# Two top-2 mixture-of-experts layers around a time-mix attention layer

A Trainium2 kernel in raw Bass, and a series of changes to it. Each change is traced through the code, then its result is given.

The kernel runs six expert passes, two for each of three groups of units, over 106 tiles of 256 rows; each tile takes two halves. SP loads row tiles and stores results, Pool scatters rows to expert order and gathers them back by indirect DMA, the tensor engine does transposes and matmuls into PSUM, and the scalar and vector engines evacuate, normalise, route and combine. `make_plan` places the side work (normalisation, routing and the time-mix layer) between halves under cost limits and buffer holds, and every engine walks the same PLAN. The residual stays in `xres` in SBUF, and `up_w` and `qkv_w` are split into two fp16 parts before the halves begin. Counted semaphores order all of it, with many wait values computed by `count` from positions in PLAN.

## The inputs

The reference program's inputs, by name, type and shape:

~~~text
L0_attn_x: float32 [8, 512, 128]
L0_attn_time_mix_k: float32 [1, 1, 128]
L0_attn_time_mix_v: float32 [1, 1, 128]
L0_attn_time_mix_r: float32 [1, 1, 128]
L0_attn_time_decay: float32 [128]
L0_attn_time_first: float32 [128]
L0_attn_Wk: float32 [128, 128]
L0_attn_Wv: float32 [128, 128]
L0_attn_Wr: float32 [128, 128]
L0_attn_Wo: float32 [128, 128]
L0_ffn_gate_w: float32 [128, 8]
L0_ffn_w1: float32 [8, 128, 512]
L0_ffn_w3: float32 [8, 128, 512]
L0_ffn_w2: float32 [8, 512, 128]
~~~

## The kernel

This version passes the check below. Parts that the changes do not touch are left out, as marked.

~~~python
from collections import Counter
from contextlib import ExitStack
import concourse.bass as bass
from concourse import mybir
ALU = mybir.AluOpType
ACT = mybir.ActivationFunctionType
AX = mybir.AxisListType
F32 = mybir.dt.float32
F16 = mybir.dt.float16
BF16 = mybir.dt.bfloat16
I32 = mybir.dt.int32
U8 = mybir.dt.uint8
P = 128
B, S, D = 8, 512, 128
E, F, TOPK = 8, 512, 2
FC = F // P
JU = S // P
UNITS = (3, 3, 2)
GROUPS = len(UNITS)
U0 = tuple(sum(UNITS[:g]) for g in range(GROUPS))
UG = max(UNITS)
JG = UG * JU
T = 256
TH = T // P
NT = tuple((u * S * TOPK + E * (T - 1)) // T for u in UNITS)
RUNS = 2 * GROUPS
START = tuple(sum(NT[q % GROUPS] for q in range(r)) for r in range(RUNS + 1))
TILES = START[RUNS]
HALVES = 2 * TILES
EPS = 1e-5
WS = 64.0
MAGIC = 0x5F3759DF
NEG = -1e30
BIG = 3e38
WRING = 4
SLOTS = 2
RING = 2 * SLOTS
LOOPED = 148
NORM = [("stats", 0), ("rsqrt", 1), ("norm", 2), ("hi", 3), ("lo", 4), ("turn", 4), ("xnT", 5), ("logits", 6),
        ("keep", 7)]
MIX = [("combine", 0), ("mstats", 1), ("mrsqrt", 2), ("mnorm", 3), ("hi_m", 4), ("lo_m", 5), ("turn_m", 6),
       ("xT", 7), ("pk", 8), ("k", 9), ("pv", 9), ("v", 10), ("pr", 10), ("peak", 10), ("gaps", 11), ("r", 11),
       ("exps", 12), ("exps2", 12), ("sum_a", 14), ("sum_b", 15), ("weigh", 16), ("total", 17), ("divide", 18),
       ("divide2", 19), ("att", 20), ("out", 21), ("add", 22)]
CHOOSE = [("pick", 0), ("pick2", 1), ("count", 2), ("place", 3), ("place2", 4), ("scatter", 5), ("tiles", 5)]
ATT = [step for step, _ in MIX].index("att") + 1
HOLDS = [("turn", "A", "xnT"), ("turn_m", "A", "xT"), ("pv", "A", "v"), ("out", "A", "add"), ("count", "A", "place2"),
         ("logits", "B", "keep"), ("pk", "B", "k"), ("pr", "B", "r"), ("count", "B", "place"),
         ("norm", "xn", "lo"), ("mnorm", "xn", "lo_m"), ("xnT", "xnT", "keep"), ("pick", "routing", "tiles"),
         ("peak", "gaps", "exps2"), ("exps", "exps", "total"), ("sum_a", "sums", "att")]
COST = {"dve": {"combine": 1.5, "stats": 1.2, "mstats": 1.2, "rsqrt": 1.5, "mrsqrt": 1.5, "norm": 1.3, "mnorm": 1.3,
                "lo": 0.6, "lo_m": 0.6, "peak": 1.2, "gaps": 1.4, "sum_a": 1.2, "sum_b": 1.2, "weigh": 1.2,
                "total": 1.2, "divide": 1.5, "divide2": 1.7, "att": 1.5, "add": 0.6, "pick": 1.3, "pick2": 1.3,
                "place": 2.2, "place2": 1.2, "tiles": 1.7},
        "act": {"hi": 0.5, "hi_m": 0.5, "xnT": 0.5, "keep": 0.2, "xT": 1.0, "k": 0.5, "v": 0.5, "r": 0.5,
                "exps": 1.7, "exps2": 1.7, "count": 2.6}}
ROOM = {"dve": 2.9, "act": 4}
def make_plan():
    chains = []
    def chain(steps, run, b, first, follows=()):
        chains.append((steps, run, b, first, list(follows), []))
        return chains[-1]
    def route(run, normed):
        chain(CHOOSE, run, 0, 0, normed)
    for run in range(1, GROUPS):
        route(run, [chain(NORM, run, b, 0) for b in range(UNITS[run])])
    for g in range(GROUPS):
        stored = 2 * START[g + 1] + 2
        mixed = [chain(MIX, g, b, stored + 3 + 4 * b) for b in range(UNITS[g])]
        route(GROUPS + g, [chain(NORM, GROUPS + g, b, 0, [mixed[b]]) for b in range(UNITS[g])])
    for g in range(GROUPS - 1):
        stored = 2 * START[GROUPS + g + 1] + 2
        for b in range(UNITS[g]):
            chain([("combine", 0), ("write", 3)], GROUPS + g, b, stored + 3 + 4 * b)
    first = range(UNITS[0])
    plan = [(-1, "stats", 0, b) for b in first] + [(-1, "rsqrt", 0, 0)]
    for b in first:
        plan += [(-1, step, 0, b) for step, _ in NORM[2:]]
    plan += [(-1, step, 0, 0) for step, _ in CHOOSE]
    held = {}
    for half in range(HALVES):
        load = Counter()
        for g in range(RUNS - 1):
            if half == 2 * START[g + 1] + 2:
                plan += [(half, "gather", g, b) for b in range(UNITS[g % GROUPS])]
        for k, (steps, run, b, start, follows, done) in enumerate(chains):
            lane = [c for c in chains[:k] if c[0] is steps]
            while len(done) < len(steps):
                step, at = steps[len(done)]
                due = done[-1] + at - steps[len(done) - 1][1] if done else start
                takes = [what for name, what, _ in HOLDS if name == step]
                frees = [what for _, what, name in HOLDS if name == step]
                if (half < due or any(len(c[5]) <= len(done) for c in lane[-1:])
                        or any(len(c[5]) < len(c[0]) or c[5][-1] >= half for c in follows)
                        or any(held.get(what) is not None for what in takes if what not in frees)
                        or step == "xT" and any(c[5] and len(c[5]) < ATT for c in lane[:-1])
                        or step == "keep" and any(len(c[5]) < 2 or c[5][1] >= half for c in chains
                                                  if c[0] is CHOOSE and c[1] < run)
                        or any(load[eng] and load[eng] + COST[eng].get(step, 0) > ROOM[eng] for eng in COST
                               if step in COST[eng])):
                    break
                for what in frees:
                    held[what] = None
                for what in takes:
                    held[what] = k
                for eng in COST:
                    load[eng] += COST[eng].get(step, 0)
                done.append(half)
                plan.append((half, step, run, b))
    assert all(len(c[5]) == len(c[0]) for c in chains)
    last = [(HALVES, step, RUNS - 1, b) for step in ("gather", "combine", "write") for b in range(UNITS[-1])]
    return plan + last
PLAN = make_plan()
def count(steps, upto):
    order = [p[1:] for p in PLAN if p[1] in steps]
    return order.index(upto) + 1
def wait(eng, sem, value):
    if not isinstance(value, int) or value > 0:
        eng.wait_ge(sem, value)
def in_order(eng, half, step, halves, before_halves=None):
    for _, name, run, b in (p for p in PLAN if p[0] < 0):
        step(name, run, b)
# ... lines 123 to 130 left out
    for stop in stops:
# ... lines 132 to 136 left out
        for _, name, run, b in (p for p in PLAN if LOOPED <= p[0] < HALVES and -(-p[0] // RING) * RING == stop):
            step(name, run, b)
def last_steps(step):
    for _, name, run, b in (p for p in PLAN if p[0] == HALVES):
        step(name, run, b)
def macaron_kernel(nc, x, channel_vecs, att_w, gate, w1, w3, w2, out):
    with ExitStack() as ctx:
        def sb(name, shape, dt=F32):
            return ctx.enter_context(nc.sbuf_tensor(name, shape, dt))
        def ps(name, shape, dt=F32):
            return ctx.enter_context(nc.psum_tensor(name, shape, dt))
        def sem(name):
            return ctx.enter_context(nc.semaphore(name))
        rows_in = [nc.dram_tensor(f"rows_in{g}", (NT[g] * T, 2 * D), F16, kind="Internal").ap() for g in range(GROUPS)]
        rows_out = [nc.dram_tensor(f"rows_out{g}", (NT[g] * T, D), F32, kind="Internal").ap() for g in range(GROUPS)]
# ... lines 152 to 162 left out
        wfull = sb("wfull", [P, S])
        ident = sb("ident", [P, P])
        ident16 = sb("ident16", [P, P], F16)
        upper = sb("upper", [P, P], BF16)
        ones16 = sb("ones16", [P, P], BF16)
        zrow = sb("zrow", [P, 2 * D], F16)
        e_desc = sb("e_desc", [P, JG, E])
        t_iota = sb("t_iota", [P, max(NT), E])
        stats = sb("stats", [P, JU, 6])
        mv = sb("mv", [P, B, JU, 2])
        var = sb("var", [P, B, JU])
        bits = sb("bits", [P, B, JU], I32)
        rstd = sb("rstd", [P, B, JU])
        nwt = sb("nwt", [P, B, JU])
        xn = sb("xn", [P, 2, JU, D])
        parts = sb("parts", [P, B * JU, 2 * D], F16)
        xnT = sb("xnT", [P, S])
        logit = sb("logit", [P, JG, E])
        rt = [sb(f"rt{i}", [P, JG, E]) for i in range(3)]
        pick = [sb(f"pick{i}", [P, JG, E]) for i in range(2)]
        mx = [sb(f"mx{i}", [P, JG]) for i in range(2)]
        kx = sb("kx", [P, JG])
        chosen = sb("chosen", [P, JG, E], BF16)
# ... lines 186 to 188 left out
        ne = sb("ne", [P, 6, E])
        nei = sb("nei", [P, E], I32)
        tcmp = sb("tcmp", [P, max(NT), E])
        teid = sb("teid", [P, TILES + 1])
# ... lines 193 to 249 left out
        s_slots = sem("slots_made")
        s_routed = sem("routed")
        s_scat = [sem(f"scattered{g}") for g in range(GROUPS)]
        s_rin = [sem(f"tile_in{i}") for i in range(SLOTS)]
        s_turn = sem("tile_turned")
        s_rT = sem("tile_copied")
        s_up = sem("up_done")
        s_sil = sem("silu_done")
        s_h = sem("h_made")
        s_y = sem("down_done")
        s_yrow = sem("y_copied")
        s_yst = [sem(f"y_stored{i}") for i in range(SLOTS)]
        s_gat = [sem(f"gathered{b}") for b in range(UG)]
        s_comb = sem("combined")
        s_min = sem("minmax_made")
        s_exp = sem("exps_made")
        s_sums = sem("sums_made")
        s_att = sem("att_made")
        s_out = sem("out_stored")
        block = ctx.enter_context(nc.Block())
        A_STEPS = ("turn", "turn_m", "pv", "out", "count")
        B_STEPS = ("logits", "pk", "pr", "count")
        NORMS = ("norm", "mnorm")
        SPLITS = {"norm": "hi", "mnorm": "hi_m"}
        def units(run, b):
            u = U0[run % GROUPS] + b
            return u, slice(u * JU, (u + 1) * JU)
        def tile_of(n, k):
            return (n - k) // 2 + k // 2, k // 2
        def xn_slot(name, run, b):
            return (count(NORMS, (name, run, b)) - 1) % 2
        @block.sync
        def _(sp):
            xv = x.rearrange("b (j p) d -> p (b j) d", p=P)
            ov = out.rearrange("b (j p) d -> p (b j) d", p=P)
            for u in range(UNITS[0]):
                sp.dma_start(xres[:, u * JU:(u + 1) * JU, :], xv[:, u * JU:(u + 1) * JU, :]).then_inc(s_x[0], 16)
            sp.dma_start(gate_w[:], gate).then_inc(s_small, 16)
            sp.dma_start(vecs[:], channel_vecs).then_inc(s_small, 16)
            sp.dma_start(att_raw[:], att_w).then_inc(s_small, 16)
            def fill(g):
                sp.dma_start(rows_in[g].rearrange("(p r) c -> p r c", p=P),
                             zrow[:, None, :].to_broadcast([P, NT[g] * TH, 2 * D])).then_inc(s_fill[g], 16)
            sp.wait_ge(s_zrow, 1)
            fill(0)
            def stage(k, e):
                for n, a in enumerate((w1, w3)):
                    sp.dma_start(stage_w[:, n, k, :], a[bass.ds(e, 1), :, :].rearrange("e d f -> d (e f)")
                                 ).then_inc(s_stage[k], 16)
            for k in range(WRING):
                stage(k, k)
            sp.dma_start(down_w[:], w2.rearrange("e (c p) d -> p e c d", p=P)).then_inc(s_w2, 16)
            for g in range(1, GROUPS):
                js = slice(U0[g] * JU, (U0[g] + UNITS[g]) * JU)
                sp.dma_start(xres[:, js, :], xv[:, js, :]).then_inc(s_x[g], 16)
                fill(g)
            for e in range(WRING, E):
                sp.wait_ge(s_uplo, e - WRING + 1)
                stage(e % WRING, e)
            def rows(tensors, t):
                run = max(r for r in range(RUNS) if START[r] <= t)
                i = t - START[run]
                return tensors[run % GROUPS][i * T:(i + 1) * T, :].rearrange("(h p) c -> p h c", p=P)
            def load(t):
                if t in START:
                    run = START.index(t)
                    sp.wait_ge(s_scat[run % GROUPS], 16 * TOPK * JU * UNITS[run % GROUPS] * (run // GROUPS + 1))
                wait(sp, s_turn, t - SLOTS + 1)
                sp.dma_start(rin[:, t % SLOTS, :, :], rows(rows_in, t)).then_inc(s_rin[t % SLOTS], 16)
            def store(t):
                sp.wait_ge(s_yrow, t + 1)
                sp.dma_start(rows(rows_out, t), yrow[:, t % SLOTS, :, :]).then_inc(s_yst[t % SLOTS], 16)
            def step(name, run, b):
                if name == "write":
                    u, js = units(run, b)
                    sp.wait_ge(s_comb, count(("combine",), ("combine", run, b)))
                    sp.dma_start(ov[:, js, :], xres[:, js, :]).then_inc(s_out, 16)
            for t in range(SLOTS):
                load(t)
            for t in range(TILES + 1):
                if t + SLOTS < TILES:
                    load(t + SLOTS)
                if t >= 1:
                    store(t - 1)
                for _, name, run, b in (p for p in PLAN if p[0] in (2 * t, 2 * t + 1)):
                    step(name, run, b)
            sp.wait_ge(s_out, 16 * B)
        @block.gpsimd
        def _(pool):
            pool.memset(ident[:], 0.0).then_inc(s_const, 1)
            pool.memset(upper[:], 0.0).then_inc(s_const, 1)
            pool.wait_ge(s_const, 2)
            pool.affine_select(out=ident[:], in_=ident[:], compare_op=ALU.not_equal, fill=1.0, base=0,
                               pattern=[[-1, P]], channel_multiplier=1).then_inc(s_const, 1)
            pool.affine_select(out=upper[:], in_=upper[:], compare_op=ALU.is_ge, fill=1.0, base=0,
                               pattern=[[-1, P]], channel_multiplier=1).then_inc(s_const, 1)
            pool.wait_ge(s_const, 4)
            pool.tensor_copy(ident16[:], ident[:]).then_inc(s_const, 1)
            pool.iota(e_desc[:], [[0, JG], [-1, E]], E, 0, allow_small_or_imprecise_dtypes=True).then_inc(s_const, 1)
            pool.iota(t_iota[:], [[1, max(NT)], [0, E]], 0, 0, allow_small_or_imprecise_dtypes=True).then_inc(s_const, 1)
            for _, name, run, b in PLAN:
                g = run % GROUPS
                if name == "scatter":
                    pool.wait_ge(s_slots, run + 1)
                    pool.wait_ge(s_lo, max(count(("lo", "lo_m"), ("lo", run, i)) for i in range(UNITS[g])))
                    if run < GROUPS:
                        pool.wait_ge(s_fill[g], 16)
                    for j in range(U0[g] * JU, (U0[g] + UNITS[g]) * JU):
                        for c in range(TOPK):
                            pool.indirect_dma_start(
                                rows_in[g][:], bass.IndirectOffsetOnAxis(ap=slot[:, c, j:j + 1], axis=0),
                                parts[:, j, :], None).then_inc(s_scat[g], 16)
                if name == "gather":
                    if b == 0:
                        for k in range(SLOTS):
                            pool.wait_ge(s_yst[k], 16 * len(range(k, START[run + 1], SLOTS)))
                    before = [p[1:] for p in PLAN if p[1] == "gather" and p[3] == b]
                    if before.index((name, run, b)):
                        _, last_run, _ = before[before.index((name, run, b)) - 1]
                        pool.wait_ge(s_comb, count(("combine",), ("combine", last_run, b)))
                    for j in range(JU):
                        for c in range(TOPK):
                            pool.indirect_dma_start(
                                yg[:, b, c, j, :], None, rows_out[g][:],
                                bass.IndirectOffsetOnAxis(ap=slot[:, c, (U0[g] + b) * JU + j:(U0[g] + b) * JU + j + 1], axis=0)
                            ).then_inc(s_gat[b], 16)
        @block.scalar
        def _(act):
            act.wait_ge(s_small, 16 * 3)
            act.activation(wdec[:, 0:1], vecs[:, 3:4], ACT.Exp).then_inc(s_wexp, 1)
            def split_weights():
                with act.Fori(0, E // WRING) as i:
                    for k in range(WRING):
                        act.wait_ge(s_stage[k], 32 * i + 32)
                        act.activation(up_w[:, bass.ds(i * WRING + k, 1), 0::2, :].rearrange("p e a f -> p (e a) f"),
                                       stage_w[:, :, k, :], ACT.Copy, scale=WS).then_inc(s_uphi, 1)
                act.wait_ge(s_qf, 1)
                act.activation(qkv_w[:, :, 0, :], qkv_f[:], ACT.Copy, scale=WS).then_inc(s_qhi, 1)
            def copy_T(t, slot, halves_done=0):
                act.wait_ge(s_turn, t + 1)
                wait(act, s_up, halves_done)
                act.activation(rT[:, slot, :, :], pT[:], ACT.Copy).then_inc(s_rT, 1)
            def copy_y(t, slot, rounds):
                act.wait_ge(s_y, 2 * t + 2)
                wait(act, s_yst[slot], 16 * rounds)
                act.activation(yrow[:, slot, :, :], py[:], ACT.Copy).then_inc(s_yrow, 1)
            def half(n, k):
                t, slot = tile_of(n, k)
                if k % 2 == 0 and not (isinstance(n, int) and n == HALVES - 2):
                    copy_T(t + 1, (slot + 1) % SLOTS, n)
                act.wait_ge(s_up, n + 1)
                act.activation(sil[:, k % 2, :], pa[k % 2][:], ACT.Silu, scale=1.0 / WS).then_inc(s_sil, 1)
                if k % 2 and not (isinstance(n, int) and n == 1):
                    copy_y(t - 1, (slot - 1) % SLOTS, (n - k - (RING if k == 1 else 0)) // RING)
            def step(name, run, b):
                u, js = units(run, b)
                me = (name, run, b)
                if name in ("hi", "hi_m"):
                    src = ("norm" if name == "hi" else "mnorm", run, b)
                    act.wait_ge(s_xn, count(NORMS, src))
                    act.activation(parts[:, js, 0:D], xn[:, xn_slot(*src), :, :], ACT.Copy).then_inc(s_hi, 1)
                if name == "xnT":
                    act.wait_ge(s_afull, count(A_STEPS, ("turn", run, b)))
                    wait(act, s_bfull, count(("xnT",), me) and last_logits(run, b))
                    act.activation(xnT[:], bkA[:], ACT.Copy).then_inc(s_aread, 1)
                if name == "keep":
                    act.wait_ge(s_bfull, count(B_STEPS, ("logits", run, b)))
                    wait(act, s_chosen, run)
                    act.activation(logit[:, b * JU:(b + 1) * JU, :],
                                   bkB[:, 0:JU * E].rearrange("p (j e) -> p j e", e=E), ACT.Copy).then_inc(s_bread, 1)
                if name == "count":
                    act.wait_ge(s_chosen, run + 1)
                    jg = JU * UNITS[run % GROUPS]
                    act.activation(ed[:, 0, 0:jg], ed[:, 1, 0:jg], ACT.Exp).then_inc(s_ed, 1)
                if name == "xT":
                    act.wait_ge(s_afull, count(A_STEPS, ("turn_m", run, b)))
                    act.activation(xT[:, u % 2, :, 2:S + 2], bkA[:].bitcast(F16).rearrange("p (h s) -> p h s", h=2),
                                   ACT.Copy).then_inc(s_aread, 1)
                if name == "k":
                    act.wait_ge(s_bfull, count(B_STEPS, ("pk", run, b)))
                    wait(act, s_att, count(("att",), ("att", run, b)) - 2)
                    act.activation(kk[:, u % 2, :], bkB[:], ACT.Copy, scale=1.0 / WS).then_inc(s_bread, 1)
                if name == "v":
                    act.wait_ge(s_afull, count(A_STEPS, ("pv", run, b)))
                    act.activation(vv[:, u % 2, :], bkA[:], ACT.Copy, scale=0.5 / WS).then_inc(s_aread, 1)
                if name == "r":
                    act.wait_ge(s_bfull, count(B_STEPS, ("pr", run, b)))
                    act.activation(tr[:, u % 2, :], bkB[:], ACT.Tanh, scale=0.5 / WS).then_inc(s_bread, 1)
                if name == "exps":
                    act.wait_ge(s_min, count(("gaps",), ("gaps", run, b)))
                    wait(act, s_sums, count(("total",), ("total", run, b)) - 1)
                    act.activation(e1[:], mn[:], ACT.Exp)
                if name == "exps2":
                    act.activation(e2[:], mxx[:], ACT.Exp, scale=-1.0).then_inc(s_exp, 1)
            def last_logits(run, b):
                i = count(("logits",), ("logits", run, b))
                order = [p[1:] for p in PLAN if p[1] == "logits"]
                return count(B_STEPS, order[i - 2]) if i >= 2 else 0
            in_order(act, half, step, before_halves=lambda: (split_weights(), copy_T(0, 0)), halves=HALVES - RING)
            for n in range(HALVES - RING, HALVES):
                half(n, n % RING)
            copy_y(TILES - 1, (TILES - 1) % SLOTS, (TILES - 1) // SLOTS)
        @block.vector
        def _(dve):
            chained = [0]
            def link(ins):
                chained[0] += 1
                ins.then_inc(s_chain, 1)
                dve.wait_ge(s_chain, chained[0])
            dve.memset(zrow[:], 0.0).then_inc(s_zrow, 1)
            dve.memset(ones16[:], 1.0)
            dve.memset(one_s[:], 1.0)
            dve.memset(pp[:, 0:1], NEG)
            dve.memset(aa[:, 0:1], 0.0)
            dve.memset(bb[:, 0:1], 0.0)
            dve.memset(wfull[:], 0.0)
            dve.memset(teid[:], 0.0)
            link(dve.memset(xT[:, :, :, 0:2], 0.0))
            def statistics(run, b):
                u, js = units(run, b)
                for j in range(JU):
                    ins = dve.bn_stats(stats[:, j, :], xres[:, js, :][:, j, :])
                link(ins)
                for j in range(JU):
                    ins = dve.bn_aggr(mv[:, u, j, :], stats[:, j, :])
                link(ins)
            def rsqrt(bs):
                v, r, w = var[:, bs, :], rstd[:, bs, :], nwt[:, bs, :]
                link(dve.tensor_scalar(v, mv[:, bs, :, 1], EPS, None, ALU.add))
                link(dve.tensor_scalar(bits[:, bs, :], v.bitcast(I32), 1, None, ALU.logical_shift_right))
                link(dve.tensor_scalar(r.bitcast(I32), bits[:, bs, :], -1.0, float(MAGIC), ALU.mult, ALU.add))
                for _ in range(3):
                    link(dve.tensor_tensor(w, r, r, ALU.mult))
                    link(dve.scalar_tensor_tensor(w, w, -0.5, v, ALU.mult, ALU.mult))
                    link(dve.scalar_tensor_tensor(r, w, 1.5, r, ALU.add, ALU.mult))
            def normalise(name, run, b):
                u, js = units(run, b)
                i, at = count(NORMS, (name, run, b)), xn_slot(name, run, b)
                if i > 2:
                    order = [p[1:] for p in PLAN if p[1] in NORMS]
                    old, orun, ob = order[i - 3]
                    dve.wait_ge(s_hi, count(("hi", "hi_m"), (SPLITS[old], orun, ob)))
                    if old == "norm":
                        dve.wait_ge(s_afull, count(A_STEPS, ("turn", orun, ob)))
                for j in range(JU):
                    ins = dve.tensor_scalar(xn[:, at, j, :], xres[:, js, :][:, j, :], mv[:, u, j, 0:1], rstd[:, u, j:j + 1],
                                            ALU.subtract, ALU.mult)
                ins.then_inc(s_xn, 1)
            def parts_lo(name, run, b):
                u, js = units(run, b)
                src = ("norm" if name == "lo" else "mnorm", run, b)
                dve.wait_ge(s_xn, count(NORMS, src))
                dve.wait_ge(s_hi, count(("hi", "hi_m"), (SPLITS[src[0]], run, b)))
                dve.tensor_tensor(parts[:, js, D:2 * D], xn[:, xn_slot(*src), :, :], parts[:, js, 0:D],
                                  ALU.subtract).then_inc(s_lo, 1)
            def pick_expert(run, c):
                g = run % GROUPS
                jg = JU * UNITS[g]
                lg, masked, first, picked = logit[:, 0:jg, :], rt[0][:, 0:jg, :], rt[1][:, 0:jg, :], pick[c][:, 0:jg, :]
                def per_token(v):
                    return v[:, 0:jg, None].to_broadcast([P, jg, E])
                if c == 0:
                    dve.wait_ge(s_const, 7)
                    dve.wait_ge(s_bread, max(count(B_STEPS, ("logits", run, b)) for b in range(UNITS[g])))
                src = masked if c else lg
                link(dve.tensor_reduce(mx[c][:, 0:jg], src, AX.X, ALU.max))
# ... lines 516 to 545 left out
            def place2(run):
# ... lines 547 to 556 left out
                for c in range(TOPK):
                    link(dve.tensor_reduce(slotf[:, c, 0:jg], rt[1 + c][:, 0:jg, :], AX.X, ALU.add))
                dve.tensor_copy(slot[:, :, js], slotf[:, :, 0:jg]).then_inc(s_slots, 1)
            def tiles_and_weights(run):
                g, n0 = run % GROUPS, START[run]
# ... lines 562 to 572 left out
                link(dve.tensor_scalar(wts[:, 0, js], mx[1][:, 0:jg], 1.0 / WS, None, ALU.mult))
                dve.tensor_tensor(wts[:, 1, js], wts[:, 0, js], ed[:, 0, 0:jg], ALU.mult).then_inc(s_routed, 1)
            def weights():
                dve.wait_ge(s_small, 16 * 3)
# ... lines 577 to 581 left out
                for i in range(3):
                    dve.tensor_scalar(qkv_f[:, i, :], att_raw[:, i, :], vecs[:, i:i + 1], None, ALU.mult)
                    ins = dve.tensor_scalar(qkv_f[:, 3 + i, :], att_raw[:, i, :], omix[:, i:i + 1], None, ALU.mult)
                ins.then_inc(s_qf, 1)
                with dve.Fori(0, E // WRING) as i:
                    for k in range(WRING):
                        e = i * WRING + k
                        dve.wait_ge(s_uphi, e + 1)
                        dve.scalar_tensor_tensor(
                            up_w[:, bass.ds(e, 1), 1::2, :].rearrange("p e a f -> p (e a) f"), stage_w[:, :, k, :], WS,
                            up_w[:, bass.ds(e, 1), 0::2, :].rearrange("p e a f -> p (e a) f"),
                            ALU.mult, ALU.subtract).then_inc(s_uplo, 1)
                dve.wait_ge(s_qf, 1)
                dve.wait_ge(s_qhi, 1)
                dve.scalar_tensor_tensor(qkv_w[:, :, 1, :], qkv_f[:], WS, qkv_w[:, :, 0, :],
                                         ALU.mult, ALU.subtract).then_inc(s_qlo, 1)
            def half(n, k):
                dve.wait_ge(s_sil, n + 1)
                wait(dve, s_y, n - RING + 1)
                dve.tensor_tensor(h[:, k, :, :].rearrange("p c t -> p (c t)"), sil[:, k % 2, :], pb[k % 2][:],
                                  ALU.mult).then_inc(s_h, 1)
            def combine(run, b):
                g, (u, js) = run % GROUPS, units(run, b)
                runs = [p[2] for p in PLAN if p[1] == "gather" and p[3] == b]
                dve.wait_ge(s_gat[b], 16 * TOPK * JU * (runs.index(run) + 1))
                for c in range(TOPK):
                    for j in range(JU):
                        xj = xres[:, js, :][:, j, :]
                        ins = dve.scalar_tensor_tensor(xj, yg[:, b, c, j, :], wts[:, c, u * JU + j:u * JU + j + 1],
                                                       xj, ALU.mult, ALU.add)
                    if c == 0:
                        link(ins)
                ins.then_inc(s_comb, 1)
                dve.wait_ge(s_comb, count(("combine",), ("combine", run, b)))
            def step(name, run, b):
                u, _ = units(run, b)
                k, v, r = kk[:, u % 2, :], vv[:, u % 2, :], tr[:, u % 2, :]
                if name == "combine":
                    combine(run, b)
                if name in ("stats", "mstats"):
                    if name == "stats" and run < GROUPS:
                        dve.wait_ge(s_x[run], 16 * (UNITS[0] if run == 0 else 1))
                    statistics(run, b)
                if name in ("rsqrt", "mrsqrt"):
                    rsqrt(slice(u, u + 1) if name == "mrsqrt" or run else slice(0, UNITS[0]))
                if name in NORMS:
                    normalise(name, run, b)
                if name in ("lo", "lo_m"):
                    parts_lo(name, run, b)
                if name == "pick":
                    pick_expert(run, 0)
                if name == "pick2":
                    pick_expert(run, 1)
                if name == "place":
# ... lines 636 to 644 left out
                if name == "gaps":
                    wait(dve, s_exp, count(("exps2",), ("exps2", run, b)) - 1)
                    dve.tensor_scalar(mn[:, 0, :], dd[:], 0.0, None, ALU.min)
                    dve.tensor_scalar(mxx[:, 0, :], dd[:], 0.0, None, ALU.max)
                    dve.tensor_scalar(mn[:, 1, :], dd[:], wdec[:, 1:2], 0.0, ALU.add, ALU.min)
                    dve.tensor_scalar(mxx[:, 1, :], dd[:], wdec[:, 1:2], 0.0, ALU.add, ALU.max).then_inc(s_min, 1)
                if name == "sum_a":
                    dve.wait_ge(s_exp, count(("exps2",), ("exps2", run, b)))
                    dve.wait_ge(s_aread, count(A_STEPS, ("pv", run, b)))
                    link(dve.tensor_tensor(kv[:], e2[:, 1, :], v, ALU.mult))
# ... lines 655 to 661 left out
                if name == "total":
                    dve.tensor_tensor(num[:], num[:], tm[:], ALU.add)
                    dve.tensor_tensor(den[:], den[:], e2[:, 0, :], ALU.add).then_inc(s_sums, 1)
                    dve.wait_ge(s_sums, count(("total",), ("total", run, b)))
                if name == "divide":
                    dve.wait_ge(s_bread, count(B_STEPS, ("pr", run, b)))
# ... lines 668 to 674 left out
                if name == "add":
                    u, js = units(run, b)
                    at = count(A_STEPS, ("out", run, b))
                    dve.wait_ge(s_afull, at)
                    dve.tensor_tensor(xres[:, js, :], xres[:, js, :], bkA[:].rearrange("p (j d) -> p j d", d=D),
                                      ALU.add).then_inc(s_aread, 1)
                    dve.wait_ge(s_aread, at)
            in_order(dve, half, step, before_halves=weights, halves=HALVES)
            last_steps(step)
        @block.tensor
        def _(pe):
# ... lines 686 to 688 left out
            def turn_tile(t, slot):
                loads = t // SLOTS + 1 if isinstance(t, int) else (t - slot) // SLOTS + 1
                pe.wait_ge(s_rin[slot], 16 * loads)
                wait(pe, s_rT, t)
                for part in range(2):
                    for hh in range(TH):
                        mm = pe.transpose(pT[:, part, hh * P:(hh + 1) * P],
                                          rin[:, slot, hh, part * D:(part + 1) * D], ident16[:])
                mm.then_inc(s_turn, 1)
            def up_chunk(k, c, e):
                for bank, w in ((pa[k % 2], 0), (pb[k % 2], 2)):
                    for i, (wp, xp) in enumerate(((0, 0), (0, 1), (1, 0))):
                        at = 2 * ((w + wp) * F + (k % 2 * (FC // 2) + c) * P)
                        mm = pe.matmul(bank[:, c * T:(c + 1) * T],
                                       up_bytes[:, bass.ds(e * (2 * 4 * F) + at, 2 * P)].bitcast(F16),
                                       rT[:, k // 2, xp, :], start=(i == 0), stop=(i == 2))
                return mm
            def down(n, k, e):
                pe.wait_ge(s_h, n + 1)
                if k % 2 == 0:
                    wait(pe, s_yrow, tile_of(n, k)[0])
                for c in range(FC // 2):
                    at = 4 * (k % 2 * (FC // 2) + c) * D
                    w = down_bytes[:, bass.ds(e * (4 * FC * D) + at, 4 * D)].bitcast(F32)
                    for hh in range(TH):
                        mm = pe.matmul(py[:, hh, :], h[:, k, c, hh * P:(hh + 1) * P], w,
                                       start=(k % 2 == 0 and c == 0 and hh == 0),
                                       stop=(k % 2 == 1 and c == FC // 2 - 1), skip_group_check=True)
                mm.then_inc(s_y, 1)
            experts = [None] * SLOTS
            def load_expert(t, slot):
                both = pe.value_load(eid[0:1, bass.ds(t, 1)], min_val=0, max_val=E * E - 1)
                experts[slot] = pe.snap(both % E, min_val=0, max_val=E - 1)
                return both
            def half(n, k):
                t, slot = tile_of(n, k)
                looped = not isinstance(n, int)
                if not looped and k % 2 == 0 and t in START:
                    pe.wait_ge(s_routed, START.index(t) + 1)
                if k % 2 == 0 and not (looped and k == 2):
                    both = load_expert(t, slot)
# ... lines 730 to 744 left out
            def bank_free(s_read, uses):
                wait(pe, s_read, uses - 1)
            def project(u, i, bank):
                n = 0
                for f, start in ((i, 2), (3 + i, 1)):
                    for wp, xp in ((0, 0), (0, 1), (1, 0)):
                        mm = pe.matmul(bank[:], qkv_w[:, f, wp, :], xT[:, u % 2, xp, start:start + S],
                                       start=(n == 0), stop=(n == 5))
                        n += 1
                return mm
            def step(name, run, b):
                u, js = units(run, b)
                me = (name, run, b)
                if name in A_STEPS:
                    bank_free(s_aread, count(A_STEPS, me))
                if name in B_STEPS:
                    bank_free(s_bread, count(B_STEPS, me))
                if name == "turn":
                    pe.wait_ge(s_xn, count(NORMS, ("norm", run, b)))
                    for j in range(JU):
                        mm = pe.transpose(bkA[:, j * P:(j + 1) * P], xn[:, xn_slot("norm", run, b), j, :], ident[:])
                    mm.then_inc(s_afull, 1)
                if name == "logits":
                    pe.wait_ge(s_small, 16 * 3)
                    pe.wait_ge(s_aread, count(A_STEPS, ("turn", run, b)))
                    for j in range(JU):
                        mm = pe.matmul(bkB[:, j * E:(j + 1) * E], xnT[:, j * P:(j + 1) * P], gate_w[:],
                                       start=True, stop=True)
                    mm.then_inc(s_bfull, 1)
                if name == "count":
                    pe.wait_ge(s_chosen, run + 1)
                    cols = UNITS[run % GROUPS] * JU * E
                    cv = chosen[:].rearrange("p j e -> p (j e)")[:, 0:cols]
                    pe.matmul(bkB[:, 0:cols], ones16[:], cv, start=True, stop=True).then_inc(s_bfull, 1)
                    pe.matmul(bkA[:, 0:cols], upper[:], cv, start=True, stop=True).then_inc(s_afull, 1)
                if name == "turn_m":
                    pe.wait_ge(s_lo, count(("lo", "lo_m"), ("lo_m", run, b)))
                    a16 = bkA[:].bitcast(F16)
                    for part in range(2):
                        for j in range(JU):
                            mm = pe.transpose(a16[:, part * S + j * P:part * S + (j + 1) * P],
                                              parts[:, u * JU + j, part * D:(part + 1) * D], ident16[:])
                    mm.then_inc(s_afull, 1)
                if name == "pk":
                    pe.wait_ge(s_qlo, 1)
                    pe.wait_ge(s_aread, count(A_STEPS, ("turn_m", run, b)))
                    project(u, 0, bkB).then_inc(s_bfull, 1)
                if name == "pv":
                    project(u, 1, bkA).then_inc(s_afull, 1)
                if name == "pr":
                    project(u, 2, bkB).then_inc(s_bfull, 1)
                if name == "out":
                    pe.wait_ge(s_att, count(("att",), ("att", run, b)))
                    for j in range(JU):
                        mm = pe.matmul(bkA[:, j * P:(j + 1) * P], att[:, j * P:(j + 1) * P], att_raw[:, 3, :],
                                       start=True, stop=True)
                    mm.then_inc(s_afull, 1)
            def weights_in():
                turn_tile(0, 0)
                pe.wait_ge(s_uplo, E)
                pe.wait_ge(s_w2, 16)
            in_order(pe, half, step, before_halves=weights_in, halves=HALVES - RING)
# ... lines 807 to 810 left out
def kernel(L0_attn_x, L0_attn_time_mix_k, L0_attn_time_mix_v, L0_attn_time_mix_r, L0_attn_time_decay,
# ... lines 812 to 828 left out
    args = [nc.dram_tensor(f"in_{n}", a.shape, mybir.dt.from_np(a.dtype), kind="ExternalInput").ap()
            for n, a in arrays.items()]
    out = nc.dram_tensor("out_0", (B, S, D), F32, kind="ExternalOutput").ap()
# ... lines 832 to 835 left out
~~~

## The check

Each version is built for the chip and then run in the instruction-level simulator with its race detector on. The run must end, and the outputs must be finite and agree with the reference within bounds. A version can fail by a data race (a PSUM bank conflict among them), a semaphore race, a deadlock, NaN or inf, wrong values, a read of memory that it has not written, or a refusal by the build. The simulator fills memory that was never written with NaN and refuses most reads of bytes that still belong to an earlier tile.

## Change 1, to the kernel above

~~~diff
--- before.py
+++ after.py
@@ -38,7 +38,7 @@
 LOOPED = 148
 NORM = [("stats", 0), ("rsqrt", 1), ("norm", 2), ("hi", 3), ("lo", 4), ("turn", 4), ("xnT", 5), ("logits", 6),
         ("keep", 7)]
-MIX = [("combine", 0), ("mstats", 1), ("mrsqrt", 2), ("mnorm", 3), ("hi_m", 4), ("lo_m", 5), ("turn_m", 6),
+MIX = [("mstats", 1), ("mrsqrt", 2), ("mnorm", 3), ("hi_m", 4), ("lo_m", 5), ("turn_m", 6),
        ("xT", 7), ("pk", 8), ("k", 9), ("pv", 9), ("v", 10), ("pr", 10), ("peak", 10), ("gaps", 11), ("r", 11),
        ("exps", 12), ("exps2", 12), ("sum_a", 14), ("sum_b", 15), ("weigh", 16), ("total", 17), ("divide", 18),
        ("divide2", 19), ("att", 20), ("out", 21), ("add", 22)]
@@ -48,7 +48,7 @@
          ("logits", "B", "keep"), ("pk", "B", "k"), ("pr", "B", "r"), ("count", "B", "place"),
          ("norm", "xn", "lo"), ("mnorm", "xn", "lo_m"), ("xnT", "xnT", "keep"), ("pick", "routing", "tiles"),
          ("peak", "gaps", "exps2"), ("exps", "exps", "total"), ("sum_a", "sums", "att")]
-COST = {"dve": {"combine": 1.5, "stats": 1.2, "mstats": 1.2, "rsqrt": 1.5, "mrsqrt": 1.5, "norm": 1.3, "mnorm": 1.3,
+COST = {"dve": {"combine": 2.1, "stats": 1.2, "mstats": 1.2, "rsqrt": 1.5, "mrsqrt": 1.5, "norm": 1.3, "mnorm": 1.3,
                 "lo": 0.6, "lo_m": 0.6, "peak": 1.2, "gaps": 1.4, "sum_a": 1.2, "sum_b": 1.2, "weigh": 1.2,
                 "total": 1.2, "divide": 1.5, "divide2": 1.7, "att": 1.5, "add": 0.6, "pick": 1.3, "pick2": 1.3,
                 "place": 2.2, "place2": 1.2, "tiles": 1.7},
@@ -66,12 +66,12 @@
         route(run, [chain(NORM, run, b, 0) for b in range(UNITS[run])])
     for g in range(GROUPS):
         stored = 2 * START[g + 1] + 2
-        mixed = [chain(MIX, g, b, stored + 3 + 4 * b) for b in range(UNITS[g])]
+        mixed = [chain(MIX, g, b, stored + 7 + 7 * b) for b in range(UNITS[g])]
         route(GROUPS + g, [chain(NORM, GROUPS + g, b, 0, [mixed[b]]) for b in range(UNITS[g])])
     for g in range(GROUPS - 1):
         stored = 2 * START[GROUPS + g + 1] + 2
         for b in range(UNITS[g]):
-            chain([("combine", 0), ("write", 3)], GROUPS + g, b, stored + 3 + 4 * b)
+            chain([("write", 0)], GROUPS + g, b, stored + 9 + 6 * b)
     first = range(UNITS[0])
     plan = [(-1, "stats", 0, b) for b in first] + [(-1, "rsqrt", 0, 0)]
     for b in first:
@@ -82,7 +82,7 @@
         load = Counter()
         for g in range(RUNS - 1):
             if half == 2 * START[g + 1] + 2:
-                plan += [(half, "gather", g, b) for b in range(UNITS[g % GROUPS])]
+                plan += [(half, step, g, b) for b in range(UNITS[g % GROUPS]) for step in ("gather", "combine")]
         for k, (steps, run, b, start, follows, done) in enumerate(chains):
             lane = [c for c in chains[:k] if c[0] is steps]
             while len(done) < len(steps):
@@ -260,6 +260,7 @@
         s_yrow = sem("y_copied")
         s_yst = [sem(f"y_stored{i}") for i in range(SLOTS)]
         s_gat = [sem(f"gathered{b}") for b in range(UG)]
+        s_first = sem("pool_chain")
         s_comb = sem("combined")
         s_min = sem("minmax_made")
         s_exp = sem("exps_made")
@@ -373,6 +374,21 @@
                                 yg[:, b, c, j, :], None, rows_out[g][:],
                                 bass.IndirectOffsetOnAxis(ap=slot[:, c, (U0[g] + b) * JU + j:(U0[g] + b) * JU + j + 1], axis=0)
                             ).then_inc(s_gat[b], 16)
+                if name == "combine":
+                    u, js = units(run, b)
+                    runs = [p[2] for p in PLAN if p[1] == "gather" and p[3] == b]
+                    pool.wait_ge(s_routed, run + 1)
+                    pool.wait_ge(s_gat[b], 16 * TOPK * JU * (runs.index(run) + 1))
+                    done = count(("combine",), ("combine", run, b))
+                    y, w = yg[:, b, :, :, :], wts[:, :, js]
+                    for c in range(TOPK):
+                        pool.tensor_tensor(y[:, c, :, :], y[:, c, :, :], w[:, c, :, None].to_broadcast([P, JU, D]),
+                                           ALU.mult).then_inc(s_first, 1)
+                    pool.wait_ge(s_first, 3 * done - 1)
+                    pool.tensor_tensor(y[:, 0, :, :], y[:, 0, :, :], y[:, 1, :, :], ALU.add).then_inc(s_first, 1)
+                    pool.wait_ge(s_first, 3 * done)
+                    pool.tensor_tensor(xres[:, js, :], xres[:, js, :], y[:, 0, :, :], ALU.add).then_inc(s_comb, 1)
+                    pool.wait_ge(s_comb, done)
         @block.scalar
         def _(act):
             act.wait_ge(s_small, 16 * 3)
@@ -600,26 +616,13 @@
                 wait(dve, s_y, n - RING + 1)
                 dve.tensor_tensor(h[:, k, :, :].rearrange("p c t -> p (c t)"), sil[:, k % 2, :], pb[k % 2][:],
                                   ALU.mult).then_inc(s_h, 1)
-            def combine(run, b):
-                g, (u, js) = run % GROUPS, units(run, b)
-                runs = [p[2] for p in PLAN if p[1] == "gather" and p[3] == b]
-                dve.wait_ge(s_gat[b], 16 * TOPK * JU * (runs.index(run) + 1))
-                for c in range(TOPK):
-                    for j in range(JU):
-                        xj = xres[:, js, :][:, j, :]
-                        ins = dve.scalar_tensor_tensor(xj, yg[:, b, c, j, :], wts[:, c, u * JU + j:u * JU + j + 1],
-                                                       xj, ALU.mult, ALU.add)
-                    if c == 0:
-                        link(ins)
-                ins.then_inc(s_comb, 1)
-                dve.wait_ge(s_comb, count(("combine",), ("combine", run, b)))
             def step(name, run, b):
                 u, _ = units(run, b)
                 k, v, r = kk[:, u % 2, :], vv[:, u % 2, :], tr[:, u % 2, :]
-                if name == "combine":
-                    combine(run, b)
                 if name in ("stats", "mstats"):
-                    if name == "stats" and run < GROUPS:
+                    if name == "mstats":
+                        dve.wait_ge(s_comb, count(("combine",), ("combine", run, b)))
+                    elif run < GROUPS:
                         dve.wait_ge(s_x[run], 16 * (UNITS[0] if run == 0 else 1))
                     statistics(run, b)
                 if name in ("rsqrt", "mrsqrt"):
~~~

The change moves combine from the vector engine to the Pool queue, placed in PLAN right after each gather, with new start offsets for the MIX and write chains and a new semaphore s_first. Two things are to be checked: whether the s_first and s_comb counts order each Pool read of yg after the write it needs, and whether every vector access to xres and wts is ordered against Pool's combine.

Each combine adds 3 to `s_first` (two multiplies, one add) and 1 to `s_comb`. PLAN lists 16 combines, one per run and unit, since MIX and the write chains no longer name the step. Pool walks them in order, so `done` goes from 1 to 16 and `s_first` stands at 3·done − 3 on entry. `3 * done - 1` therefore needs both multiplies, and `3 * done` the add. The multiplies wait for `s_gat[b]`, 128 per gather, and the next gather into the same `b` waits for `s_comb`. Every read of `yg` stands behind its write.

The last write of `wts` increments `s_routed`, and Pool waits for `run + 1`. CHOOSE follows the run's NORM chains, and `parts_lo` waits for `s_xn`, so normalise has finished reading `xres` by then. In runs 3 to 5 the earlier `add` has finished too.

After Pool's last add, `mstats` and `write` wait for `s_comb`. A group's `wts` are rewritten only after its MIX chains, behind those `mstats` waits. Both places hold. Worked through with the new offsets, `place2` of runs 3 to 5 falls at halves 100, 140 and 166, before halves 104, 142 and 180, where the scalar engine wants their first tiles.

Verdict: it passes the check.

Result: the version passed the check.

## Change 2, to the kernel above

~~~diff
--- before.py
+++ after.py
@@ -40,12 +40,13 @@
         ("keep", 7)]
 MIX = [("combine", 0), ("mstats", 1), ("mrsqrt", 2), ("mnorm", 3), ("hi_m", 4), ("lo_m", 5), ("turn_m", 6),
        ("xT", 7), ("pk", 8), ("k", 9), ("pv", 9), ("v", 10), ("pr", 10), ("peak", 10), ("gaps", 11), ("r", 11),
-       ("exps", 12), ("exps2", 12), ("sum_a", 14), ("sum_b", 15), ("weigh", 16), ("total", 17), ("divide", 18),
+       ("exps", 12), ("exps2", 13), ("sum_a", 14), ("sum_b", 15), ("weigh", 16), ("total", 17), ("divide", 18),
        ("divide2", 19), ("att", 20), ("out", 21), ("add", 22)]
 CHOOSE = [("pick", 0), ("pick2", 1), ("count", 2), ("place", 3), ("place2", 4), ("scatter", 5), ("tiles", 5)]
 ATT = [step for step, _ in MIX].index("att") + 1
 HOLDS = [("turn", "A", "xnT"), ("turn_m", "A", "xT"), ("pv", "A", "v"), ("out", "A", "add"), ("count", "A", "place2"),
          ("logits", "B", "keep"), ("pk", "B", "k"), ("pr", "B", "r"), ("count", "B", "place"),
+         ("stats", "stats", "lo"), ("mstats", "stats", "lo_m"),
          ("norm", "xn", "lo"), ("mnorm", "xn", "lo_m"), ("xnT", "xnT", "keep"), ("pick", "routing", "tiles"),
          ("peak", "gaps", "exps2"), ("exps", "exps", "total"), ("sum_a", "sums", "att")]
 COST = {"dve": {"combine": 1.5, "stats": 1.2, "mstats": 1.2, "rsqrt": 1.5, "mrsqrt": 1.5, "norm": 1.3, "mnorm": 1.3,
@@ -54,7 +55,7 @@
                 "place": 2.2, "place2": 1.2, "tiles": 1.7},
         "act": {"hi": 0.5, "hi_m": 0.5, "xnT": 0.5, "keep": 0.2, "xT": 1.0, "k": 0.5, "v": 0.5, "r": 0.5,
                 "exps": 1.7, "exps2": 1.7, "count": 2.6}}
-ROOM = {"dve": 2.9, "act": 4}
+ROOM = {"dve": 2.5, "act": 4}
 def make_plan():
     chains = []
     def chain(steps, run, b, first, follows=()):
@@ -169,11 +170,11 @@
         e_desc = sb("e_desc", [P, JG, E])
         t_iota = sb("t_iota", [P, max(NT), E])
         stats = sb("stats", [P, JU, 6])
-        mv = sb("mv", [P, B, JU, 2])
-        var = sb("var", [P, B, JU])
-        bits = sb("bits", [P, B, JU], I32)
-        rstd = sb("rstd", [P, B, JU])
-        nwt = sb("nwt", [P, B, JU])
+        mv = sb("mv", [P, UG, JU, 2])
+        var = sb("var", [P, UG, JU])
+        bits = sb("bits", [P, UG, JU], I32)
+        rstd = sb("rstd", [P, UG, JU])
+        nwt = sb("nwt", [P, UG, JU])
         xn = sb("xn", [P, 2, JU, D])
         parts = sb("parts", [P, B * JU, 2 * D], F16)
         xnT = sb("xnT", [P, S])
@@ -466,12 +467,12 @@
             dve.memset(teid[:], 0.0)
             link(dve.memset(xT[:, :, :, 0:2], 0.0))
             def statistics(run, b):
-                u, js = units(run, b)
+                _, js = units(run, b)
                 for j in range(JU):
                     ins = dve.bn_stats(stats[:, j, :], xres[:, js, :][:, j, :])
                 link(ins)
                 for j in range(JU):
-                    ins = dve.bn_aggr(mv[:, u, j, :], stats[:, j, :])
+                    ins = dve.bn_aggr(mv[:, b, j, :], stats[:, j, :])
                 link(ins)
             def rsqrt(bs):
                 v, r, w = var[:, bs, :], rstd[:, bs, :], nwt[:, bs, :]
@@ -483,7 +484,7 @@
                     link(dve.scalar_tensor_tensor(w, w, -0.5, v, ALU.mult, ALU.mult))
                     link(dve.scalar_tensor_tensor(r, w, 1.5, r, ALU.add, ALU.mult))
             def normalise(name, run, b):
-                u, js = units(run, b)
+                _, js = units(run, b)
                 i, at = count(NORMS, (name, run, b)), xn_slot(name, run, b)
                 if i > 2:
                     order = [p[1:] for p in PLAN if p[1] in NORMS]
@@ -492,7 +493,7 @@
                     if old == "norm":
                         dve.wait_ge(s_afull, count(A_STEPS, ("turn", orun, ob)))
                 for j in range(JU):
-                    ins = dve.tensor_scalar(xn[:, at, j, :], xres[:, js, :][:, j, :], mv[:, u, j, 0:1], rstd[:, u, j:j + 1],
+                    ins = dve.tensor_scalar(xn[:, at, j, :], xres[:, js, :][:, j, :], mv[:, b, j, 0:1], rstd[:, b, j:j + 1],
                                             ALU.subtract, ALU.mult)
                 ins.then_inc(s_xn, 1)
             def parts_lo(name, run, b):
@@ -623,7 +624,7 @@
                         dve.wait_ge(s_x[run], 16 * (UNITS[0] if run == 0 else 1))
                     statistics(run, b)
                 if name in ("rsqrt", "mrsqrt"):
-                    rsqrt(slice(u, u + 1) if name == "mrsqrt" or run else slice(0, UNITS[0]))
+                    rsqrt(slice(b, b + 1) if name == "mrsqrt" or run else slice(0, UNITS[0]))
                 if name in NORMS:
                     normalise(name, run, b)
                 if name in ("lo", "lo_m"):
~~~

The change shrinks mv, var, bits, rstd and nwt to UG slots indexed by b, adds a "stats" hold, moves exps2 one half later and lowers the vector ROOM to 2.5. Two things are to be checked: whether make_plan places each run's scatter and tiles early enough for the s_scat and s_routed waits, and whether no mv or rstd slot is rewritten before its normalise has read it.

`gaps` costs 1.4, and each step from `sum_a` to `att` costs at least 1.2. Under 2.5 `gaps` shares a half with none of them, so a unit's `gaps` waits until the unit ahead has passed `att`. Worked through, `att` falls at halves 63, 73, 83 for group 0 and 112, 122, 132 for group 1. Group 1's last `add` is at 134, run 4's last NORM chain takes 136 to 143, `pick` is at 144, and `scatter` and `tiles` are at 150. The gather of run 3 is planned at 2·72 + 2 = 146, so Pool meets it first.

That gather wants 36 stores on slot 0, tiles 0 to 70. SP calls `load(72)` in iteration 70, before `store(69)`, so slot 0 has 35. `load(72)` wants 48 scatters on `s_scat[1]`; run 1 gave 24, and run 4's 24 stand behind Pool's gather. Pool waits for SP and SP for Pool.

The `stats` hold lasts from `stats` to `lo`, or `mstats` to `lo_m`, past normalise. No slot is rewritten early; the first place stops the kernel.

Verdict: it deadlocks.

Result: the version deadlocked.

~~~text
DeadlockException: Deadlock detected!
simulate(): machine quiescent with 5 timeline(s) still parked — deadlock:
  Core 0: PL waits for SP, SP waits for PL.
  The program has branches, so an instruction said to be still to come may never run.
  Core 0: PL is stuck at I-1025 (EventSemaphore, just before kernel.py:373): y_stored0 (Sem144) is 560 and must be >= 576. SP I-377 (DMACopy, kernel.py:322) would add 16, but comes 4 instructions after I-370, where SP is stuck; 17 more instructions would add to it.
  Core 0: SP is stuck at I-370 (EventSemaphore, just before kernel.py:319): scattered1 (Sem133) is 384 and must be >= 768. PL I-1104 (DMACopy, kernel.py:360) would add 16, but comes 51 instructions after I-1025, where PL is stuck; 23 more instructions would add to it.
[cut]
~~~

## Change 3, on top of change 1

~~~diff
--- before.py
+++ after.py
@@ -48,13 +48,13 @@
          ("logits", "B", "keep"), ("pk", "B", "k"), ("pr", "B", "r"), ("count", "B", "place"),
          ("norm", "xn", "lo"), ("mnorm", "xn", "lo_m"), ("xnT", "xnT", "keep"), ("pick", "routing", "tiles"),
          ("peak", "gaps", "exps2"), ("exps", "exps", "total"), ("sum_a", "sums", "att")]
-COST = {"dve": {"combine": 2.1, "stats": 1.2, "mstats": 1.2, "rsqrt": 1.5, "mrsqrt": 1.5, "norm": 1.3, "mnorm": 1.3,
+COST = {"dve": {"stats": 1.2, "mstats": 1.2, "rsqrt": 1.5, "mrsqrt": 1.5, "norm": 1.3, "mnorm": 1.3,
                 "lo": 0.6, "lo_m": 0.6, "peak": 1.2, "gaps": 1.4, "sum_a": 1.2, "sum_b": 1.2, "weigh": 1.2,
                 "total": 1.2, "divide": 1.5, "divide2": 1.7, "att": 1.5, "add": 0.6, "pick": 1.3, "pick2": 1.3,
                 "place": 2.2, "place2": 1.2, "tiles": 1.7},
         "act": {"hi": 0.5, "hi_m": 0.5, "xnT": 0.5, "keep": 0.2, "xT": 1.0, "k": 0.5, "v": 0.5, "r": 0.5,
                 "exps": 1.7, "exps2": 1.7, "count": 2.6}}
-ROOM = {"dve": 2.9, "act": 4}
+ROOM = {"dve": 2.7, "act": 4}
 def make_plan():
     chains = []
     def chain(steps, run, b, first, follows=()):
~~~

The change drops the combine entry from the vector costs and lowers the vector ROOM from 2.9 to 2.7, so make_plan computes its schedule under a different limit. Two things are to be checked: whether each run's scatter and tiles are planned before load and the tensor engine need s_scat and s_routed, and whether PLAN entries from LOOPED onward run on each engine before their results are awaited.

At 2.7 a step of 1.5 no longer shares a half with one of 1.3 or 1.4, nor 1.7 with 1.2. Worked through, `mnorm` of group 1's last unit is due at half 101 and placed at 109, its `add` at 129, and its NORM chain for run 4 takes 130 to 138. Then come `pick` 139, `count` 141, `place` 142, `place2` 143, and `scatter` and `tiles` 144. Pool therefore meets this scatter before the gather of run 3 at 146, and waits for `s_slots` at 5, which `place2` gives.

The vector engine must first pass half 142, which needs that half's Silu. The scalar engine opens half 142 with `copy_T` for tile 71 + 1 = 72 and waits for its turn. `turn_tile` wants the 37th load of slot 0. SP's `load(72)` wants 48 scatters on `s_scat[1]`; run 1 gave 24, and the other 24 are those Pool is holding. The circle is closed.

Entries from `LOOPED` = 148 onward are moved up to a multiple of RING. Half 142 lies below that, so none is reached.

Verdict: it deadlocks.

Result: the version deadlocked.

~~~text
DeadlockException: Deadlock detected!
simulate(): machine quiescent with 5 timeline(s) still parked — deadlock:
  Core 0: PL waits for DVE, DVE waits for ACT, ACT waits for PE, PE waits for SP, SP waits for PL.
  The program has branches, so an instruction said to be still to come may never run.
  Core 0: PL is stuck at I-1096 (EventSemaphore, just before kernel.py:360): slots_made (Sem130) is 4 and must be >= 5. DVE I-4972 (TensorCopy, kernel.py:575) would add 1, but comes 21 instructions after I-4931, where DVE is stuck; 1 more instruction would add to it.
  Core 0: DVE is stuck at I-4931 (EventSemaphore, just before kernel.py:617): silu_done (Sem140) is 142 and must be >= 143. ACT I-2499 (Activation, kernel.py:417) would add 1, but comes 3 instructions after I-2496, where ACT is stuck; 45 more instructions would add to it.
[cut]
~~~

## Change 4, to the kernel above

~~~diff
--- before.py
+++ after.py
@@ -40,12 +40,13 @@
         ("keep", 7)]
 MIX = [("combine", 0), ("mstats", 1), ("mrsqrt", 2), ("mnorm", 3), ("hi_m", 4), ("lo_m", 5), ("turn_m", 6),
        ("xT", 7), ("pk", 8), ("k", 9), ("pv", 9), ("v", 10), ("pr", 10), ("peak", 10), ("gaps", 11), ("r", 11),
-       ("exps", 12), ("exps2", 12), ("sum_a", 14), ("sum_b", 15), ("weigh", 16), ("total", 17), ("divide", 18),
+       ("exps", 12), ("exps2", 13), ("sum_a", 14), ("sum_b", 15), ("weigh", 16), ("total", 17), ("divide", 18),
        ("divide2", 19), ("att", 20), ("out", 21), ("add", 22)]
 CHOOSE = [("pick", 0), ("pick2", 1), ("count", 2), ("place", 3), ("place2", 4), ("scatter", 5), ("tiles", 5)]
 ATT = [step for step, _ in MIX].index("att") + 1
 HOLDS = [("turn", "A", "xnT"), ("turn_m", "A", "xT"), ("pv", "A", "v"), ("out", "A", "add"), ("count", "A", "place2"),
          ("logits", "B", "keep"), ("pk", "B", "k"), ("pr", "B", "r"), ("count", "B", "place"),
+         ("stats", "stats", "lo"), ("mstats", "stats", "lo_m"),
          ("norm", "xn", "lo"), ("mnorm", "xn", "lo_m"), ("xnT", "xnT", "keep"), ("pick", "routing", "tiles"),
          ("peak", "gaps", "exps2"), ("exps", "exps", "total"), ("sum_a", "sums", "att")]
 COST = {"dve": {"combine": 1.5, "stats": 1.2, "mstats": 1.2, "rsqrt": 1.5, "mrsqrt": 1.5, "norm": 1.3, "mnorm": 1.3,
@@ -169,11 +170,11 @@
         e_desc = sb("e_desc", [P, JG, E])
         t_iota = sb("t_iota", [P, max(NT), E])
         stats = sb("stats", [P, JU, 6])
-        mv = sb("mv", [P, B, JU, 2])
-        var = sb("var", [P, B, JU])
-        bits = sb("bits", [P, B, JU], I32)
-        rstd = sb("rstd", [P, B, JU])
-        nwt = sb("nwt", [P, B, JU])
+        mv = sb("mv", [P, UG, JU, 2])
+        var = sb("var", [P, UG, JU])
+        bits = sb("bits", [P, UG, JU], I32)
+        rstd = sb("rstd", [P, UG, JU])
+        nwt = sb("nwt", [P, UG, JU])
         xn = sb("xn", [P, 2, JU, D])
         parts = sb("parts", [P, B * JU, 2 * D], F16)
         xnT = sb("xnT", [P, S])
@@ -466,12 +467,12 @@
             dve.memset(teid[:], 0.0)
             link(dve.memset(xT[:, :, :, 0:2], 0.0))
             def statistics(run, b):
-                u, js = units(run, b)
+                _, js = units(run, b)
                 for j in range(JU):
                     ins = dve.bn_stats(stats[:, j, :], xres[:, js, :][:, j, :])
                 link(ins)
                 for j in range(JU):
-                    ins = dve.bn_aggr(mv[:, u, j, :], stats[:, j, :])
+                    ins = dve.bn_aggr(mv[:, b, j, :], stats[:, j, :])
                 link(ins)
             def rsqrt(bs):
                 v, r, w = var[:, bs, :], rstd[:, bs, :], nwt[:, bs, :]
@@ -483,7 +484,7 @@
                     link(dve.scalar_tensor_tensor(w, w, -0.5, v, ALU.mult, ALU.mult))
                     link(dve.scalar_tensor_tensor(r, w, 1.5, r, ALU.add, ALU.mult))
             def normalise(name, run, b):
-                u, js = units(run, b)
+                _, js = units(run, b)
                 i, at = count(NORMS, (name, run, b)), xn_slot(name, run, b)
                 if i > 2:
                     order = [p[1:] for p in PLAN if p[1] in NORMS]
@@ -492,7 +493,7 @@
                     if old == "norm":
                         dve.wait_ge(s_afull, count(A_STEPS, ("turn", orun, ob)))
                 for j in range(JU):
-                    ins = dve.tensor_scalar(xn[:, at, j, :], xres[:, js, :][:, j, :], mv[:, u, j, 0:1], rstd[:, u, j:j + 1],
+                    ins = dve.tensor_scalar(xn[:, at, j, :], xres[:, js, :][:, j, :], mv[:, b, j, 0:1], rstd[:, b, j:j + 1],
                                             ALU.subtract, ALU.mult)
                 ins.then_inc(s_xn, 1)
             def parts_lo(name, run, b):
@@ -623,7 +624,7 @@
                         dve.wait_ge(s_x[run], 16 * (UNITS[0] if run == 0 else 1))
                     statistics(run, b)
                 if name in ("rsqrt", "mrsqrt"):
-                    rsqrt(slice(u, u + 1) if name == "mrsqrt" or run else slice(0, UNITS[0]))
+                    rsqrt(slice(b, b + 1) if name == "mrsqrt" or run else slice(0, UNITS[0]))
                 if name in NORMS:
                     normalise(name, run, b)
                 if name in ("lo", "lo_m"):
~~~

The change shrinks mv, var, bits, rstd and nwt from B to UG slots indexed by b, adds a "stats" hold up to lo or lo_m, and plans exps2 one half later. Two things are to be checked: whether each mv and rstd slot keeps its unit's values until normalise has read them, and whether make_plan still places every scatter and tiles ahead of the s_scat and s_routed waits.

UG is 3, so unit `b` of every group uses slot `b`. A chain takes the `stats` hold at `stats` or `mstats` and gives it back at `lo` or `lo_m`, after `norm` or `mnorm`. `parts_lo` waits for `s_xn` of its own normalise, so all reads of `mv` and `rstd` have finished before another chain's `bn_aggr`. Run 0 is planned outside the holds, but its three units fill slots 0 to 2, `rsqrt(slice(0, UNITS[0]))` covers them, and all are normalised before half 0. Each slot keeps its values.

For runs 1 to 5, `scatter` must precede the previous run's gather at halves 40, 78, 108, 146, 184. `place2` must precede half 2·START[r] − 2, where the scalar engine wants the run's first tile: 36, 74, 104, 142, 180.

Worked through at 2.9, `place2` falls at 20, 30, 93, 134, 167, with `scatter` and `tiles` one half later. The entry at 167 runs at stop 168. `exps2` at offset 13 still leaves `sum_a` at 14. Every scatter and `tiles` is in time.

Verdict: it passes the check.

Result: the version passed the check.

## Change 5, on top of change 4

~~~diff
--- before.py
+++ after.py
@@ -458,6 +458,7 @@
                 ins.then_inc(s_chain, 1)
                 dve.wait_ge(s_chain, chained[0])
             dve.memset(zrow[:], 0.0).then_inc(s_zrow, 1)
+            dve.sem_inc(s_uplo, WRING)
             dve.memset(ones16[:], 1.0)
             dve.memset(one_s[:], 1.0)
             dve.memset(pp[:, 0:1], NEG)
~~~

The change has the vector engine add WRING to s_uplo near its start, before any expert's weights are split. Two things are to be checked: whether SP's waits on s_uplo keep stage from refilling a stage_w slot until the scalar and vector engines have read it, and whether the tensor engine's wait for s_uplo at E covers every write of up_w.

SP refills slots with `sp.wait_ge(s_uplo, e - WRING + 1)`, which asks for 1, 2, 3 and 4 as `e` goes from 4 to 7. `dve.sem_inc(s_uplo, WRING)` adds 4 right after the `zrow` memset, before any split. All four waits are met with no expert split, so they say nothing about who has read `stage_w`.

`stage(0, 4)` then writes `stage_w[:, 0, 0, :]`, the bytes that `stage(0, 0)` wrote for expert 0. SP never waits on `s_stage[0]`, so nothing shows that the first write has landed. The Trainium skill's page "DMA: Bandwidth & Descriptors" states that sharing a queue or engine does not order two DMAs; only the completion semaphore does. The two writes of `stage_w` race, and on a chip expert 0's split could read rows of expert 4.

The tensor engine's wait for `E` = 8 is a second fault: 4 plus the splits of experts 0 to 3 already reach it, with the low parts in `up_w` for experts 4 to 7 unwritten. It is met later, since SP refills while the weights are still being staged.

Verdict: it fails with a data race.

Result: the version failed with a data race.

~~~text
RaceCondition: Single-core race (core 0)
WRITE(stage_w) without proper synchronization with prior op WRITE(stage_w) that updates stage_in0 to 16, but this WRITE only waited on stage_in0 >= 0. Both are SDMA packets (numbered per (queue, engine) ring, over the whole run, in the order their producers registered them): prior is packets on HWDGE queue of SP (qSPDynamicHW) engines 0,1,2,3,4,5,6,7,8,9,10,11,12,13,14,15 (#7 on engine 0); current is packets on HWDGE queue of SP (qSPDynamicHW) engines 0,1,2,3,4,5,6,7,8,9,10,11,12,13,14,15 (#20 on engine 0): same ring (engine 0), but no packet from #7 up to (not including) #20 carries DMB or WB [cut]
[cut]
~~~

## Change 6, on top of change 1

~~~diff
--- before.py
+++ after.py
@@ -33,12 +33,13 @@
 NEG = -1e30
 BIG = 3e38
 WRING = 4
+XSLOTS = 3
 SLOTS = 2
 RING = 2 * SLOTS
 LOOPED = 148
 NORM = [("stats", 0), ("rsqrt", 1), ("norm", 2), ("hi", 3), ("lo", 4), ("turn", 4), ("xnT", 5), ("logits", 6),
         ("keep", 7)]
-MIX = [("mstats", 1), ("mrsqrt", 2), ("mnorm", 3), ("hi_m", 4), ("lo_m", 5), ("turn_m", 6),
+MIX = [("combine", 0), ("mstats", 1), ("mrsqrt", 2), ("mnorm", 3), ("hi_m", 4), ("lo_m", 5), ("turn_m", 6),
        ("xT", 7), ("pk", 8), ("k", 9), ("pv", 9), ("v", 10), ("pr", 10), ("peak", 10), ("gaps", 11), ("r", 11),
        ("exps", 12), ("exps2", 12), ("sum_a", 14), ("sum_b", 15), ("weigh", 16), ("total", 17), ("divide", 18),
        ("divide2", 19), ("att", 20), ("out", 21), ("add", 22)]
@@ -48,13 +49,13 @@
          ("logits", "B", "keep"), ("pk", "B", "k"), ("pr", "B", "r"), ("count", "B", "place"),
          ("norm", "xn", "lo"), ("mnorm", "xn", "lo_m"), ("xnT", "xnT", "keep"), ("pick", "routing", "tiles"),
          ("peak", "gaps", "exps2"), ("exps", "exps", "total"), ("sum_a", "sums", "att")]
-COST = {"dve": {"combine": 2.1, "stats": 1.2, "mstats": 1.2, "rsqrt": 1.5, "mrsqrt": 1.5, "norm": 1.3, "mnorm": 1.3,
+COST = {"dve": {"stats": 1.2, "mstats": 1.2, "rsqrt": 1.5, "mrsqrt": 1.5, "norm": 1.3, "mnorm": 1.3,
                 "lo": 0.6, "lo_m": 0.6, "peak": 1.2, "gaps": 1.4, "sum_a": 1.2, "sum_b": 1.2, "weigh": 1.2,
                 "total": 1.2, "divide": 1.5, "divide2": 1.7, "att": 1.5, "add": 0.6, "pick": 1.3, "pick2": 1.3,
                 "place": 2.2, "place2": 1.2, "tiles": 1.7},
         "act": {"hi": 0.5, "hi_m": 0.5, "xnT": 0.5, "keep": 0.2, "xT": 1.0, "k": 0.5, "v": 0.5, "r": 0.5,
                 "exps": 1.7, "exps2": 1.7, "count": 2.6}}
-ROOM = {"dve": 2.9, "act": 4}
+ROOM = {"dve": 2.7, "act": 4}
 def make_plan():
     chains = []
     def chain(steps, run, b, first, follows=()):
~~~

The change puts a combine step at the head of MIX, drops combine's vector cost, lowers the vector ROOM to 2.7 and defines a constant XSLOTS. Two things are to be checked: whether Pool, walking PLAN, adds each unit's weighted yg rows into xres exactly once per run, and whether the values that count gives for combine match the increments of s_first and s_comb at every wait.

At half 40 `make_plan` lists gather and combine for each unit of run 0. MIX now begins with `("combine", 0)` too, so the chain of run 0, unit 0 lists the same combine again at half 47. The eight units of runs 0 to 2 each appear twice, and Pool acts on every entry. The second pass multiplies rows of `yg` that already hold weighted values and adds them to `xres` again.

`count` uses `order.index`, which returns the first position. After half 40 `s_first` stands at 9 and `s_comb` at 3. The repeated combine gets `done` = 1: its gather wait is met, it issues two multiplies, and `pool.wait_ge(s_first, 3 * done - 1)` asks for 2, long passed. The add then reads `yg` with no wait on those multiplies, which is a race.

By the Trainium skill's "GPSIMD Engine Reference" each core serves its own 16 partitions, so the stale read across cores that the page describes does not arise here; the doubled sum is wrong all the same. The repeated write of `xres` against `mstats`, whose `s_comb` wait is already met, comes later in Pool's sequence.

Verdict: it fails with a data race.

Result: the version failed with a data race.

~~~text
RaceCondition: Single-core race (core 0)
READ(yg) without proper synchronization with prior op WRITE(yg) which is Pool instruction #113, but this READ is only synchronized with Pool instructions through #112.
Prior Instruction I-849 :  PL TensorTensor wait:S[gathered0]>=128 out=[dt.float32@yg_set:[[3072, 128], [1, 512]]] in=[dt.float32@yg_set:[[3072, 128], [1, 512]], dt.float32@wts_set:[[64, 128], [1, 4], [0, 128]]] op=AluOpType.mult  update:S[pool_chain]++1
Current Instruction I-852 :  PL TensorTensor wait:S[pool_chain]>=2 out=[dt.float32@yg_set:[[3072, 128], [1, 512]]] in=[dt.float32@yg_set:[[3072, 128], [1, 512]], dt.float32@yg_set+512:[[3072, 128], [1, 512]]] op=AluOpType.add  update:S[pool_chain]++1
~~~
